# A change to a kernel

A Trainium2 kernel in Tile for eight cores. Each change is traced through the code before it is run; then its result is given, and at the end why.

## The inputs

From the reference program:

~~~python
kernel_name = 'mk_sandwich_d1_jaxref_r2_a9e720'
_drawn_inputs = setup_float32
def setup_float32(seed: int=0):
    np.random.seed(seed)
    _w = jnp.asarray
    def _L0_attn_setup():
        import jax, jax.numpy as jnp
        import numpy as np
        H = 16
        W = 128
        NEG = -1000000000.0
        key = jax.random.key(0)
        k1, k2 = jax.random.split(key)
        x = jax.random.normal(k1, (4, 2048, 512), dtype=jnp.float32)
        w_qkv = jax.random.normal(k2, (512, 1536), dtype=jnp.float32) * 0.02
        return {'x': x, 'w_qkv': w_qkv}
    _L0_attn_in = _L0_attn_setup()
    def _L0_ffn_setup():
        import jax, jax.numpy as jnp
        import numpy as np
        B, S, H, F, E = (8, 1024, 512, 2048, 8)
        INIT_LAMBDA = 0.2
        key = jax.random.key(0)
        ks = jax.random.split(key, 12)
        std = 0.02
        return {'hidden_states': jax.random.normal(ks[0], (B, S, H), jnp.float32), 'gate_w1': jax.random.normal(ks[1], (H, H), jnp.float32) * 0.01, 'gate_b1': jnp.zeros((H,), jnp.float32), 'gate_w2': jax.random.normal(ks[2], (E, H), jnp.float32) * 0.01, 'gate_b2': jnp.full((E,), INIT_LAMBDA, jnp.float32), 'W1': jax.random.normal(ks[3], (F, H), jnp.float32) * std, 'b1': jax.random.normal(ks[4], (F,), jnp.float32) * std, 'W2': jax.random.normal(ks[5], (H, F), jnp.float32) * std, 'b2': jax.random.normal(ks[6], (H,), jnp.float32) * std, 'TW1': jax.random.normal(ks[7], (E, F, H), jnp.float32) * std, 'Tb1': jax.random.normal(ks[8], (E, F), jnp.float32) * std, 'TW2': jax.random.normal(ks[9], (E, H, F), jnp.float32) * std, 'Tb2': jax.random.normal(ks[10], (E, H), jnp.float32) * std}
    _L0_ffn_in = _L0_ffn_setup()
    _d = {'L0_attn_x': _L0_attn_in['x'], 'L0_attn_w_qkv': _L0_attn_in['w_qkv'], 'L0_ffn_gate_w1': _L0_ffn_in['gate_w1'], 'L0_ffn_gate_b1': _L0_ffn_in['gate_b1'], 'L0_ffn_gate_w2': _L0_ffn_in['gate_w2'], 'L0_ffn_gate_b2': _L0_ffn_in['gate_b2'], 'L0_ffn_W1': _L0_ffn_in['W1'], 'L0_ffn_b1': _L0_ffn_in['b1'], 'L0_ffn_W2': _L0_ffn_in['W2'], 'L0_ffn_b2': _L0_ffn_in['b2'], 'L0_ffn_TW1': _L0_ffn_in['TW1'], 'L0_ffn_Tb1': _L0_ffn_in['Tb1'], 'L0_ffn_TW2': _L0_ffn_in['TW2'], 'L0_ffn_Tb2': _L0_ffn_in['Tb2']}
    _x0 = _d['L0_attn_x']
    _d['L0_attn_x'] = jax.random.normal(jax.random.fold_in(jax.random.key(0), 1), (4, 2048, 512), dtype=_x0.dtype)
    del _x0
    return _d
def setup_float32(seed=0):
    import zlib
    import numpy as np
    out = dict(_drawn_inputs(seed))
    spreads = {'L0_ffn_gate_b1': (0.0, 0.737), 'L0_ffn_gate_b2': (0.20000000298023224, 0.2)}
    factors = {'L0_ffn_gate_w1': 3.548, 'L0_ffn_Tb1': 4.153, 'L0_ffn_Tb2': 2.72}
    for name, (base, spread) in spreads.items():
        noise = np.random.default_rng([zlib.crc32(name.encode()), seed]).standard_normal(out[name].shape)
        drawn = base * np.exp(spread * noise) if base else spread * noise
        out[name] = jnp.asarray(drawn.astype(out[name].dtype))
    for name, factor in factors.items():
        out[name] = (out[name] * factor).astype(out[name].dtype)
    return out
def setup_inputs():
    return {k: jnp.asarray(v).astype(jnp.bfloat16) for k, v in setup_float32(0).items()}
~~~

## The kernel

This version passes the check below.

~~~python
from concourse import bass, mybir
from concourse.masks import make_identity
import concourse.tile as tile
BF = mybir.dt.bfloat16
F32 = mybir.dt.float32
ACT = mybir.ActivationFunctionType
ALU = mybir.AluOpType
AX = mybir.AxisListType
from concourse.libnrt import PhysicalAddress, get_dma_mask_from_physical, logical_to_physical_core_id
EPS = 1e-5
def phys_core(arm, rank):
    return logical_to_physical_core_id(arm.logical - arm.logical % 8 + rank, arm.node_id_4 & 1, trn_type="TRN2")
def input_shard_spec():
    c8 = ("core_a", "core_b", "hbm")
    return {
        "L0_attn_x": (("core_a", "core_b"), None, None),
        "L0_ffn_W1": (c8, None),
        "L0_ffn_W2": (None, c8),
        "L0_ffn_TW1": (None, c8, None),
        "L0_ffn_TW2": (None, None, c8),
    }
def kernel(tc, ins, outs):
    nc = tc.nc
    out = outs[0]
    x = ins["L0_attn_x"]
    P = 128
    SC = 32 ** -0.5
    ET = mybir.EngineType
    PE, AC, DV, PL = ET.PE, ET.Activation, ET.DVE, ET.Pool
    from contextlib import ExitStack
    with ExitStack() as es:
        pp = es.enter_context(tc.tile_pool(name="persist", bufs=1))
        big = es.enter_context(tc.tile_pool(name="big", bufs=2))
        psS = es.enter_context(tc.tile_pool(name="psS", bufs=2, space=bass.MemoryType.PSUM))
        psM = es.enter_context(tc.tile_pool(name="psM", bufs=2, space=bass.MemoryType.PSUM))
        psV = es.enter_context(tc.tile_pool(name="psV", bufs=2, space=bass.MemoryType.PSUM))
        sm = es.enter_context(tc.tile_pool(name="small", bufs=6))
        wk = es.enter_context(tc.tile_pool(name="work", bufs=2))
        W1r = pp.tile([P, 2, 8, 4, 128], BF, name="W1r")
        W2r = pp.tile([P, 2, 8, 512], BF, name="W2r")
        wq = W1r[:].rearrange("p a r k f -> p (a r k f)")[:, 0:6144].rearrange("p (k n) -> p k n", k=4)
        gw1n = W2r[:, 0, 0:4, :]
        pid = nc.sync.partition_id()
        half = pid % 2
        x1 = pp.tile([P, 9, 512], BF, name="x1")
        wv = ins["L0_attn_w_qkv"][:, :].rearrange("(k p) n -> p k n", p=P)
        for k in range(2):
            nc.scalar.dma_start(out=wq[:, k, 0:1024], in_=wv[:, k, 0:1024])
        for j in range(9):
            off = (half * (15 - 2 * j) + j) * 128
            nc.sync.dma_start(out=x1[:, j], in_=x[0, bass.ds(off, 128), :])
            if j == 2:
                for k in range(2, 4):
                    nc.sync.dma_start(out=wq[:, k, 0:1024], in_=wv[:, k, 0:1024])
            if j == 5:
                nc.sync.dma_start(out=wq[:, :, 1024:1536], in_=wv[:, :, 1024:1536])
        nc.sync.dma_start(out=gw1n, in_=ins["L0_ffn_gate_w1"][:, :].rearrange("(k p) n -> p k n", p=P))
        w2n = pp.tile([8, 512], BF, name="w2n")
        nc.sync.dma_start(out=w2n[:], in_=ins["L0_ffn_gate_w2"][:, :])
        b2c = pp.tile([8, 1], BF, name="b2c")
        nc.sync.dma_start(out=b2c[:], in_=ins["L0_ffn_gate_b2"][:].rearrange("(p o) -> p o", o=1))
        bn = pp.tile([4, 128], BF, name="bn")
        nc.sync.dma_start(out=bn[:], in_=ins["L0_ffn_gate_b1"][:].rearrange("(a b) -> a b", b=128))
        tb1 = pp.tile([9, 2048], BF, name="tb1")
        nc.sync.dma_start(out=tb1[0:8], in_=ins["L0_ffn_Tb1"][:, :])
        nc.sync.dma_start(out=tb1[8:9], in_=ins["L0_ffn_b1"][:].rearrange("(a b) -> a b", a=1))
        tb2 = pp.tile([9, 512], BF, name="tb2")
        nc.sync.dma_start(out=tb2[0:8], in_=ins["L0_ffn_Tb2"][:, :])
        nc.sync.dma_start(out=tb2[8:9], in_=ins["L0_ffn_b2"][:].rearrange("(a b) -> a b", a=1))
        tw1 = big.tile([P, 16, 512], BF, tag="big", name="tw1")
        tw2 = big.tile([P, 32, 256], BF, tag="big", name="tw2")
        w1n = pp.tile([P, 2, 512], BF, name="w1n")
        w2m = pp.tile([P, 4, 256], BF, name="w2m")
        nc.sync.dma_start(out=w1n[:], in_=ins["L0_ffn_W1"][:, :].rearrange("(k p) n -> p k n", p=P))
        nc.sync.dma_start(out=w2m[:], in_=ins["L0_ffn_W2"][:, :].rearrange("(k p) n -> p k n", p=P))
        for e in range(8):
            nc.sync.dma_start(out=tw1[16 * e:16 * e + 16], in_=ins["L0_ffn_TW1"][e].rearrange("(g f) h -> f g h", f=16))
        for e in range(8):
            nc.sync.dma_start(out=tw2[16 * e:16 * e + 16], in_=ins["L0_ffn_TW2"][e].rearrange("(g h) f -> h g f", h=16))
        ident = pp.tile([P, P], BF, name="ident")
        make_identity(nc, ident[:])
        nhalf = pp.tile([P, 1], F32, name="nhalf")
        nc.gpsimd.memset(nhalf[:], -0.5)
        gmask = pp.tile([P, 16], F32, name="gmask")
        ex8 = pp.tile([8, 8, 16], BF, name="ex8")
        gw1T = pp.tile([P, 4, 512], BF, name="gw1T")
        w2rep = pp.tile([P, 4, P], BF, name="w2rep")
        gb1 = pp.tile([P, 4], F32, name="gb1")
        gb1n = pp.tile([P, 4], F32, name="gb1n")
        xh2T = pp.tile([P, 4, 1024], BF, name="xh2T")
        hp = pp.tile([P, 4, 5], F32, name="hp")
        hs = pp.tile([P, 4], BF, name="hs")
        hsf = pp.tile([P, 4], F32, name="hsf")
        hsall = pp.tile([P, 8, 4], BF, name="hsall")
        ri = pp.tile([P, 8, 16], F32, name="ri")
        idr = ident[:].unsqueeze(1).broadcast_to([P, 4, 128])
        def mm_tile(shape, dt):
            return psM.tile(shape, dt, tag="mm", name="mm")
        def prep_T(k):
            pt = mm_tile([P, 512], BF)
            for o in range(4):
                nc.tensor.transpose(pt[:, o * 128:(o + 1) * 128], gw1n[:, o, k * 128:(k + 1) * 128], ident[:])
            nc.vector.tensor_copy(out=gw1T[:, k], in_=pt[:])
        def prep_misc():
            nc.vector.tensor_reduce(out=gmask[:], in_=ident[:].rearrange("p (e f) -> p f e", f=16), axis=AX.X, op=ALU.add)
            nc.vector.tensor_copy(out=ex8[:], in_=ident[0:8, 0:8].unsqueeze(2).broadcast_to([8, 8, 16]))
            e8 = ex8[:].rearrange("p a b -> p (a b)")
            pw = mm_tile([P, 4, 128], F32)
            for ob in range(4):
                nc.tensor.matmul(pw[:, ob], w2n[:, ob * 128:(ob + 1) * 128], e8, start=True, stop=True)
            nc.vector.tensor_scalar_mul(out=w2rep[:], in0=pw[:], scalar1=1.0 / 2048)
            pb = mm_tile([P, 4], BF)
            nc.tensor.transpose(pb[:], bn[:], ident[0:4, 0:4])
            nc.vector.tensor_copy(out=gb1[:], in_=pb[:])
            nc.vector.tensor_scalar_mul(out=gb1n[:], in0=gb1[:], scalar1=-1.0)
            nc.gpsimd.memset(hp[:, 0:2, 4:5], 0.0)
            nc.vector.tensor_scalar_mul(out=hp[:, 2:4, 4:5], in0=gb1[:, 2:4].unsqueeze(2), scalar1=128.0)
        def ln_stats(src):
            st = sm.tile([P, 6], F32, tag="bnst", name="bnst")
            nc.vector.bn_stats(out=st[:], in_=src)
            ag = sm.tile([P, 2], F32, tag="bnag", name="bnag")
            nc.vector.bn_aggr(out=ag[:], in_=st[:])
            ve = sm.tile([P, 1], F32, tag="ve", name="ve")
            nc.vector.tensor_scalar_add(out=ve[:], in0=ag[:, 1:2], scalar1=EPS)
            rs = sm.tile([P, 1], F32, tag="rs", name="rs")
            nc.gpsimd.tensor_tensor(out=rs[:], in0=ve[:], in1=nhalf[:, 0:1], op=ALU.pow)
            return ag[:, 0:1], rs[:]
        def ln_apply(dst, src, m, rs):
            nc.vector.tensor_scalar(out=dst, in0=src, scalar1=m, scalar2=rs, op0=ALU.subtract, op1=ALU.mult)
        with tc.tile_pool(name="attn", bufs=1) as pa, tc.manual_schedule(engines={PE, AC, DV, PL}):
            QT = pa.tile([P, 4, 1024], BF, name="QT")
            KT = pa.tile([P, 4, 1152], BF, name="KT")
            V = pa.tile([P, 9, 16, 33], BF, name="V")
            nc.gpsimd.memset(V[:, :, :, 32:33], 1.0)
            xT = [pa.tile([P, 4, 384], BF, name=f"xT{c}") for c in range(3)]
            xh = {}
            blk = {}
            dmy = sm.tile([1, 8], F32, tag="dmy", name="dmy")
            st1 = {}
            def As(w):
                st1[w] = ln_stats(x1[:, w])
            def Ap(w):
                xh[w] = wk.tile([P, 512], BF, tag="xh", bufs=4, name="xh")
                ln_apply(xh[w][:], x1[:, w], *st1[w])
            def T(w):
                c, i = divmod(w, 3)
                pt = mm_tile([P, 4, 128], BF)
                for k in range(4):
                    nc.tensor.transpose(pt[:, k], xh[w][:, k * 128:(k + 1) * 128], ident[:])
                (nc.scalar.copy if c == 0 else nc.vector.tensor_copy)(out=xT[c][:, :, i * 128:(i + 1) * 128], in_=pt[:])
            def QK(c, g, which):
                dst, col = ((QT, 0), (KT, 512))[which]
                n = 384 if (c < 2 or which) else 256
                ps = mm_tile([P, 512], F32)
                for k in range(4):
                    nc.tensor.matmul(ps[:, :n], wq[:, k, col + g * 128:col + (g + 1) * 128], xT[c][:, k, :n], start=(k == 0), stop=(k == 3))
                e = nc.scalar.copy if (c == 0 and which) else nc.vector.tensor_copy
                e(out=dst[:, g, c * 384:c * 384 + n], in_=ps[:, :n])
            def VV(w):
                c, i = divmod(w, 3)
                ps = mm_tile([P, 512], F32)
                for k in range(4):
                    nc.tensor.matmul(ps[:], xT[c][:, k, i * 128:(i + 1) * 128], wq[:, k, 1024:1536], start=(k == 0), stop=(k == 3))
                nc.scalar.copy(out=V[:, w, :, 0:32], in_=ps[:].rearrange("p (h e) -> p h e", e=32))
            def s_tiles():
                t = [psS.tile([P, 1024], F32, tag="sc", name="sc") for _ in range(2)]
                return t, [pa.tile([P, 1024], BF, tag="PT", bufs=22, name="PT") for _ in range(2)]
            def s_exp(ps, pt):
                for a, b in zip(ps, pt):
                    nc.scalar.activation(out=b[:], in_=a[:], func=ACT.Exp, scale=SC)
            def D1(w, gp):
                q0 = max(w - 1, 0)
                ps, pt = s_tiles()
                for gg in range(2):
                    for r in range(4):
                        g, o = gp * 2 + gg, (r % 2) * 512 + gg * 256
                        nc.tensor.matmul(ps[r // 2][:, o:o + 256], KT[r * 32:r * 32 + 32, g, w * 128:(w + 1) * 128], QT[r * 32:r * 32 + 32, g, q0 * 128:q0 * 128 + 256], start=True, stop=True)
                        for q in range(2):
                            blk[(w, q0 + q, g * 4 + r)] = pt[r // 2][:, o + q * 128:o + (q + 1) * 128]
                s_exp(ps, pt)
            def D2(w, n):
                ps, pt = s_tiles()
                for g in range(4):
                    for r in range(4):
                        o = (r % 2) * 512 + g * 128
                        nc.tensor.matmul(ps[r // 2][:, o:o + 128], KT[r * 32:r * 32 + 32, g, w * 128:(w + 1) * 128], QT[r * 32:r * 32 + 32, g, n * 128:(n + 1) * 128], start=True, stop=True)
                        blk[(w, n, g * 4 + r)] = pt[r // 2][:, o:o + 128]
                s_exp(ps, pt)
            att = {}
            xh2 = {}
            def PV(n, hf):
                ks = [w for w in (n - 1, n, n + 1) if w >= 0]
                if hf == 0:
                    att[n] = wk.tile([P, 512], BF, tag="att", bufs=3, name="att")
                ps = psV.tile([P, 8, 33], F32, tag="pv", name="pv")
                for hh in range(8):
                    h = hf * 8 + hh
                    for w in ks:
                        nc.tensor.matmul(ps[:, hh], blk[(w, n, h)], V[:, w, h], start=(w == ks[0]), stop=(w == ks[-1]))
                r = ri[:, n, hf * 8:hf * 8 + 8]
                nc.vector.reciprocal(out=r, in_=ps[:, :, 32])
                nc.vector.tensor_tensor(out=att[n][:, hf * 256:(hf + 1) * 256].rearrange("p (h e) -> p h e", e=32), in0=ps[:, :, 0:32], in1=r.unsqueeze(2).broadcast_to([P, 8, 32]), op=ALU.mult)
            st2 = {}
            def L1(n):
                st2[n] = ln_stats(att[n][:])
            def L2(n):
                y = wk.tile([P, 512], BF, tag="y", name="y")
                ln_apply(y[:], att[n][:], *st2[n])
                nc.vector.tensor_tensor(out=x1[:, n], in0=x1[:, n], in1=y[:], op=ALU.add)
                st2[n] = ln_stats(x1[:, n])
            def L3(n):
                xh2[n] = wk.tile([P, 512], BF, tag="xh2", name="xh2")
                ln_apply(xh2[n][:], x1[:, n], *st2[n])
            def T3(n):
                pt = mm_tile([P, 4, 128], BF)
                for k in range(4):
                    nc.tensor.transpose(pt[:, k], xh2[n][:, k * 128:(k + 1) * 128], ident[:])
                nc.vector.tensor_copy(out=xh2T[:, :, n * 128:(n + 1) * 128], in_=pt[:])
            def G(c, o):
                t0, n = ((0, 384), (384, 384), (768, 128), (896, 128))[c]
                ps = psS.tile([P, 384], F32, tag="sc", name="gps") if o % 2 and (c, o) != (0, 1) else mm_tile([P, 384], F32)
                for k in range(4):
                    nc.tensor.matmul(ps[:, :n], gw1T[:, k, o * 128:(o + 1) * 128], xh2T[:, k, t0:t0 + n], start=(k == 0), stop=(k == 3))
                gj = wk.tile([P, 384], BF, tag="gj", name="gj")
                if c == 3 and o >= 2:
                    nc.vector.tensor_scalar(out=gj[:, :n], in0=ps[:, :n], scalar1=gb1n[:, o:o + 1], scalar2=0.0, op0=ALU.max, op1=ALU.add, accum_out=hp[:, o, c:c + 1])
                else:
                    nc.scalar.activation(out=gj[:, :n], in_=ps[:, :n], func=ACT.Relu, bias=gb1[:, o:o + 1], accum_out=hp[:, o, c:c + 1])
            def DG(w):
                nc.scalar.activation(out=dmy[:], in_=gb1[0:1, 0:1].broadcast_to([1, 8]), func=ACT.Gelu_apprx_tanh)
            env = dict(As=As, Ap=Ap, L1=L1, L2=L2, L3=L3, DG=DG, T=T, QK=QK, VV=VV, D1=D1, D2=D2, PV=PV, T3=T3, G=G, PT_=prep_T, PM=prep_misc)
            def run(text):
                for tok in text.split():
                    name, *a = tok.split(":")
                    if name == "QKb":
                        c, g = map(int, a)
                        QK(c, g, 0)
                        QK(c, g, 1)
                    else:
                        env[name](*map(int, a))
            run("""
            As:0 As:1 Ap:0 T:0 As:2 Ap:1 T:1 Ap:2 T:2 QKb:0:0 QKb:0:1 As:3
            D1:0:0 As:4 QKb:0:2 Ap:3 QKb:0:3
            D1:0:1 Ap:4 T:3 VV:0 As:5 T:4
            D1:1:0 VV:1 Ap:5 T:5 QK:1:0:0 As:6
            D1:1:1 VV:2 Ap:6 QK:1:1:0 As:7
            D2:1:2 QK:1:2:0 QK:1:3:0 PV:0:0 Ap:7
            D1:2:0 PV:0:1 As:8 QK:1:0:1 L1:0
            D1:2:1 QK:1:1:1 Ap:8 QK:1:2:1 L2:0
            D2:2:3 QK:1:3:1 PV:1:0 PV:1:1 L3:0
            D1:3:0 L1:1 VV:3 T:6 T:7
            D1:3:1 L2:1 T3:0 VV:4 T:8
            D2:3:4 L3:1 PV:2:0 PV:2:1 PM
            D1:4:0 L1:2 QK:2:0:0 QK:2:1:0 VV:5
            D1:4:1 L2:2 T3:1 QK:2:2:0 QK:2:3:0 QK:2:0:1
            D2:4:5 L3:2 PV:3:0 PV:3:1 PT_:0
            D1:5:0 L1:3 QK:2:1:1 QK:2:2:1 T3:2 PT_:1
            D1:5:1 L2:3 QK:2:3:1 VV:6
            D2:5:6 L3:3 PV:4:0 PV:4:1
            D1:6:0 L1:4 VV:7 T3:3 PT_:2
            D1:6:1 L2:4 VV:8 PT_:3
            D2:6:7 L3:4 PV:5:0 PV:5:1
            D2:8:7 L1:5 T3:4 G:0:0 G:0:1
            D1:7:0 L2:5 PV:6:0 PV:7:0
            D1:7:1 L3:5 T3:5 PV:6:1 L1:6 PV:7:1 L1:7 DG:0
            L2:6 G:0:2 G:0:3 L2:7 G:1:0 L3:6 G:1:1 G:1:2 T3:6 G:1:3 L3:7 G:2:0 G:2:1
            G:2:2 G:2:3 T3:7 G:3:0 G:3:2 G:3:1 G:3:3
            """)
            nc.vector.tensor_reduce(out=hsf[:], in_=hp[:], axis=AX.X, op=ALU.add)
            nc.vector.tensor_copy(out=hs[:], in_=hsf[:])
        with tc.tile_pool(name="ffn", bufs=1) as pf:
            with tc.collective(replica_groups=[list(range(8))], shared_outs=[hsall[:], W1r[:], W2r[:]], sems=5) as cc:
                s = cc.sems
                inc = cc.remote_dma_broadcast_einops(hsall[:], hs[:], remote_sem=s[0], repeat="R p f -> S p R f")
                cc.wait_inc(s[0], inc, acquire=[hsall[:]])
                def m_tile(wt, fb, u):
                    if fb == 0:
                        ps = psS.tile([P, 2, 4, 128], F32, tag="sc", name="mg")
                        hbs = [(u * 2 + i, ps[:, i]) for i in range(2)]
                    elif u == 0:
                        hbs = [(i, psV.tile([P, 4, 128], F32, tag="pv", name="mg")[:]) for i in range(2)]
                    else:
                        hbs = [(2 + i, psM.tile([P, 4, 128], F32, tag="mm", name="mg")[:]) for i in range(2)]
                    for hb, ps in hbs:
                        lhs = w1n[:, fb, hb * 128:(hb + 1) * 128] if wt == 0 else w2m[:, hb, fb * 128:(fb + 1) * 128]
                        nc.tensor.matmul(ps, lhs, idr, start=True, stop=False)
                    return hbs
                def m_add(wt, fb, hbs, S):
                    for hb, ps in hbs:
                        for q in range(8):
                            lhs = tw1[:, fb * 8 + q, hb * 128:(hb + 1) * 128] if wt == 0 else tw2[:, hb * 8 + q, fb * 128:(fb + 1) * 128]
                            nc.tensor.matmul(ps[:, :, q * 16:(q + 1) * 16], lhs, G[:], start=False, stop=(q == 7))
                        (nc.vector.tensor_copy if hb == 1 else nc.scalar.copy)(out=S[:, :, 0, hb], in_=ps)
                        nc.vector.tensor_copy(out=S[:, :, 1, hb], in_=S[:, :, 0, hb])
                def m_send(wt, fb, S):
                    dst = (W1r[:, fb].rearrange("p r k f -> p r (k f)"), W2r[:, fb])[wt]
                    sem = s[1 + wt * 2 + fb]
                    inc = cc.remote_dma_broadcast_einops(dst, S[:].rearrange("p b t k f -> p (b t) (k f)"), remote_sem=sem, rearrange="R P S F -> S P R F")
                    cc.wait_inc(sem, inc, acquire=[dst])
                with tc.manual_schedule(engines={PE, AC, DV}):
                    t00 = [m_tile(0, 0, u) for u in range(2)]
                    t01 = [m_tile(0, 1, 0)]
                    pg = psM.tile([P, 4], F32, tag="mm", name="pg")
                    nc.tensor.matmul(pg[:], ex8[:].rearrange("p a b -> p (a b)"), b2c[:].broadcast_to([8, 4]), start=True, stop=False)
                    hv = hsall[:].rearrange("p (b t) o -> p t o b", t=2)
                    for t in range(2):
                        for ob in range(4):
                            nc.tensor.matmul(pg[:], w2rep[:, ob], hv[:, t, ob], start=False, stop=(t == 1 and ob == 3))
                    G = pp.tile([P, 4, 16], BF, name="G")
                    nc.vector.tensor_tensor(out=G[:], in0=gmask[:].unsqueeze(1).broadcast_to([P, 4, 16]), in1=pg[:].unsqueeze(2).broadcast_to([P, 4, 16]), op=ALU.mult)
                    go = pp.tile([9, P], BF, name="go")
                    nc.gpsimd.memset(go[:], 1.0)
                    vb = nc.vector.partition_id() // 2
                    S00 = pf.tile([P, 4, 2, 4, 128], BF, tag="S", bufs=2, name="S")
                    for hbs in t00:
                        m_add(0, 0, hbs, S00)
                    m_send(0, 0, S00)
                    t01.append(m_tile(0, 1, 1))
                    S01 = pf.tile([P, 4, 2, 4, 128], BF, tag="S", bufs=2, name="S")
                    for hbs in t01:
                        m_add(0, 1, hbs, S01)
                    m_send(0, 1, S01)
                    t10 = [m_tile(1, 0, u) for u in range(2)]
                    S10 = pf.tile([P, 4, 2, 4, 128], BF, tag="S", bufs=2, name="S")
                    for hbs in t10:
                        m_add(1, 0, hbs, S10)
                    m_send(1, 0, S10)
                    pg8 = psM.tile([8, 4], F32, tag="mm", name="pg8")
                    nc.tensor.matmul(pg8[:], ident[0:8, 0:8], b2c[:].broadcast_to([8, 4]), start=True, stop=False)
                    for t in range(2):
                        for ob in range(4):
                            nc.tensor.matmul(pg8[:], w2rep[:, ob].rearrange("p (e f) -> p f e", f=16)[:, 0], hv[:, t, ob], start=False, stop=(t == 1 and ob == 3))
                    g8 = pp.tile([8, 4], F32, name="g8")
                    nc.vector.tensor_copy(out=g8[:], in_=pg8[:])
                    nc.vector.tensor_copy(out=go[0:8, :], in_=g8[:, bass.ds(vb, 1)].broadcast_to([8, P]))
                    pmb = psM.tile([P, 16], F32, tag="mm", name="pmb")
                    for fb in range(16):
                        nc.tensor.matmul(pmb[:, fb:fb + 1], tb1[:, fb * 128:(fb + 1) * 128], go[:, 0:1], start=True, stop=True)
                    mb1 = pp.tile([P, 16], F32, name="mb1")
                    nc.vector.tensor_copy(out=mb1[:], in_=pmb[:])
                    t11 = [m_tile(1, 1, u) for u in range(2)]
                    S11 = pf.tile([P, 4, 2, 4, 128], BF, tag="S", bufs=2, name="S")
                    for hbs in t11:
                        m_add(1, 1, hbs, S11)
                    m_send(1, 1, S11)
            stage = pf.tile([P, 8, 8, 512], BF, name="stage")
            with tc.collective(replica_groups=[list(range(8))], shared_outs=[stage[:]], sems=8) as cc, tc.manual_schedule(engines={PE}):
                s = cc.sems
                uT = [big.tile([P, 16, 512], BF, tag="big", name="uT") for _ in range(2)]
                n1 = 0
                for fb in range(2):
                    for c in range(2):
                        for R in range(8):
                            if n1 % 2 == 0:
                                ps = psS.tile([P, 512], F32, tag="sc", name="u")
                            else:
                                ps = psM.tile([P, 512], F32, tag="mm", name="u")
                            n1 += 1
                            for k in range(4):
                                nc.tensor.matmul(ps[:], W1r[:, fb, R, k], xh2T[:, k, c * 512:(c + 1) * 512], start=(k == 0), stop=(k == 3))
                            nc.scalar.activation(out=uT[c][:, fb * 8 + R], in_=ps[:], func=ACT.Gelu_apprx_tanh, bias=mb1[:, R * 2 + fb:R * 2 + fb + 1])
                for j in range(8):
                    c, t = divmod(j, 4)
                    ps = psV.tile([P, 512], F32, tag="pv", name="o")
                    nc.tensor.matmul(ps[:], go[:], tb2[:], start=True, stop=False)
                    for fb in range(2):
                        for R in range(8):
                            nc.tensor.matmul(ps[:], uT[c][:, fb * 8 + R, t * 128:(t + 1) * 128], W2r[:, fb, R], start=False, stop=(fb == 1 and R == 7))
                    m, rs = ln_stats(ps[:])
                    y = wk.tile([P, 512], BF, tag="y", name="y")
                    ln_apply(y[:], ps[:], m, rs)
                    ot = stage[:, j, 0]
                    nc.vector.tensor_tensor(out=ot, in0=x1[:, j], in1=y[:], op=ALU.add)
                    for arm in tc.SwitchCoreId([mybir.EngineType.Pool, mybir.EngineType.SP], n=256):
                        rank = arm.logical % 8
                        src = phys_core(arm, rank)
                        dst = phys_core(arm, 0)
                        pa = PhysicalAddress.from_phys(dst)
                        if rank:
                            cc.remote_dma(stage[:, j, rank], ot, remote_sem=s[j], pid=pa.pnc, routing_id=pa.rid, dma_engine_mask=get_dma_mask_from_physical(src, dst))
                        else:
                            if j == 0:
                                cc.wait_entry_barrier(synchronizes=[])
                            n = sum(bin(get_dma_mask_from_physical(phys_core(arm, r), dst)).count("1") for r in range(1, 8))
                            cc.wait_inc(s[j], n, acquire=[stage[:, j]])
                            for t2 in range(2):
                                jj = 15 - j if t2 else j
                                nc.sync.dma_start(out=out[:, jj * 128:(jj + 1) * 128, :].rearrange("b p f -> p b f"), in_=stage[:, j].rearrange("p (b t) f -> p t b f", t=2)[:, t2])
~~~

## The check

Each version is built for the chip and then run in the instruction-level simulator with its race detector on. The run must end, and the outputs must be finite and agree with the reference within bounds. A version can fail by a data race, a semaphore race, a deadlock, NaN or inf, wrong values, a read of memory that it has not written, or a refusal by the build. The simulator fills memory that was never written with NaN and refuses most reads of bytes that still belong to an earlier tile. Tile gives a tile its slot at its first write; tiles of one tag take their slots in the order in which the code first writes them, while other ready work may be reordered; a deadlock over slots is found when the kernel is built.

## Change 1, to the kernel above

~~~diff
--- before.py
+++ after.py
@@ -31,15 +31,15 @@
     with ExitStack() as es:
         pp = es.enter_context(tc.tile_pool(name="persist", bufs=1))
         big = es.enter_context(tc.tile_pool(name="big", bufs=2))
-        psS = es.enter_context(tc.tile_pool(name="psS", bufs=2, space=bass.MemoryType.PSUM))
-        psM = es.enter_context(tc.tile_pool(name="psM", bufs=2, space=bass.MemoryType.PSUM))
-        psV = es.enter_context(tc.tile_pool(name="psV", bufs=2, space=bass.MemoryType.PSUM))
         sm = es.enter_context(tc.tile_pool(name="small", bufs=6))
         wk = es.enter_context(tc.tile_pool(name="work", bufs=2))
         W1r = pp.tile([P, 2, 8, 4, 128], BF, name="W1r")
         W2r = pp.tile([P, 2, 8, 512], BF, name="W2r")
         wq = W1r[:].rearrange("p a r k f -> p (a r k f)")[:, 0:6144].rearrange("p (k n) -> p k n", k=4)
         gw1n = W2r[:, 0, 0:4, :]
+        pst = ExitStack()
+        psS = pst.enter_context(tc.tile_pool(name="psS", bufs=2, space=bass.MemoryType.PSUM))
+        psM = pst.enter_context(tc.tile_pool(name="psM", bufs=4, space=bass.MemoryType.PSUM))
         pid = nc.sync.partition_id()
         half = pid % 2
         x1 = pp.tile([P, 9, 512], BF, name="x1")
@@ -88,7 +88,7 @@
         gb1 = pp.tile([P, 4], F32, name="gb1")
         gb1n = pp.tile([P, 4], F32, name="gb1n")
         xh2T = pp.tile([P, 4, 1024], BF, name="xh2T")
-        hp = pp.tile([P, 4, 5], F32, name="hp")
+        hp = pp.tile([P, 4, 6], F32, name="hp")
         hs = pp.tile([P, 4], BF, name="hs")
         hsf = pp.tile([P, 4], F32, name="hsf")
         hsall = pp.tile([P, 8, 4], BF, name="hsall")
@@ -118,15 +118,20 @@
         def ln_stats(src):
             st = sm.tile([P, 6], F32, tag="bnst", name="bnst")
             nc.vector.bn_stats(out=st[:], in_=src)
+            return ln_rest(st[:])
+        def ln_rest(st):
             ag = sm.tile([P, 2], F32, tag="bnag", name="bnag")
-            nc.vector.bn_aggr(out=ag[:], in_=st[:])
+            nc.vector.bn_aggr(out=ag[:], in_=st)
             ve = sm.tile([P, 1], F32, tag="ve", name="ve")
             nc.vector.tensor_scalar_add(out=ve[:], in0=ag[:, 1:2], scalar1=EPS)
             rs = sm.tile([P, 1], F32, tag="rs", name="rs")
             nc.gpsimd.tensor_tensor(out=rs[:], in0=ve[:], in1=nhalf[:, 0:1], op=ALU.pow)
             return ag[:, 0:1], rs[:]
-        def ln_apply(dst, src, m, rs):
-            nc.vector.tensor_scalar(out=dst, in0=src, scalar1=m, scalar2=rs, op0=ALU.subtract, op1=ALU.mult)
+        def ln_apply(dst, src, m, rs, eng=nc.vector):
+            eng.tensor_scalar(out=dst, in0=src, scalar1=m, scalar2=rs, op0=ALU.subtract, op1=ALU.mult)
+        warm = mm_tile([P, 4, 128], F32)
+        for _ in range(12):
+            nc.tensor.matmul(warm[:], ident[:], idr, start=True, stop=True)
         with tc.tile_pool(name="attn", bufs=1) as pa, tc.manual_schedule(engines={PE, AC, DV, PL}):
             QT = pa.tile([P, 4, 1024], BF, name="QT")
             KT = pa.tile([P, 4, 1152], BF, name="KT")
@@ -141,7 +146,7 @@
                 st1[w] = ln_stats(x1[:, w])
             def Ap(w):
                 xh[w] = wk.tile([P, 512], BF, tag="xh", bufs=4, name="xh")
-                ln_apply(xh[w][:], x1[:, w], *st1[w])
+                ln_apply(xh[w][:], x1[:, w], *st1[w], eng=nc.gpsimd if w >= 6 else nc.vector)
             def T(w):
                 c, i = divmod(w, 3)
                 pt = mm_tile([P, 4, 128], BF)
@@ -192,7 +197,7 @@
                 ks = [w for w in (n - 1, n, n + 1) if w >= 0]
                 if hf == 0:
                     att[n] = wk.tile([P, 512], BF, tag="att", bufs=3, name="att")
-                ps = psV.tile([P, 8, 33], F32, tag="pv", name="pv")
+                ps = mm_tile([P, 8, 33], F32)
                 for hh in range(8):
                     h = hf * 8 + hh
                     for w in ks:
@@ -203,10 +208,20 @@
             st2 = {}
             def L1(n):
                 st2[n] = ln_stats(att[n][:])
+            half_st = {}
+            def LH(n, hf):
+                if hf == 0:
+                    half_st[n] = sm.tile([P, 2, 6], F32, tag="bnst2", name="bnst2")
+                nc.vector.bn_stats(out=half_st[n][:, hf], in_=att[n][:, hf * 256:(hf + 1) * 256])
+                if hf == 1:
+                    st2[n] = ln_rest(half_st[n][:])
             def L2(n):
                 y = wk.tile([P, 512], BF, tag="y", name="y")
                 ln_apply(y[:], att[n][:], *st2[n])
-                nc.vector.tensor_tensor(out=x1[:, n], in0=x1[:, n], in1=y[:], op=ALU.add)
+                (nc.gpsimd if n < 5 else nc.vector).tensor_tensor(out=x1[:, n], in0=x1[:, n], in1=y[:], op=ALU.add)
+                if n >= 5:
+                    st2[n] = ln_stats(x1[:, n])
+            def LS(n):
                 st2[n] = ln_stats(x1[:, n])
             def L3(n):
                 xh2[n] = wk.tile([P, 512], BF, tag="xh2", name="xh2")
@@ -215,20 +230,28 @@
                 pt = mm_tile([P, 4, 128], BF)
                 for k in range(4):
                     nc.tensor.transpose(pt[:, k], xh2[n][:, k * 128:(k + 1) * 128], ident[:])
-                nc.vector.tensor_copy(out=xh2T[:, :, n * 128:(n + 1) * 128], in_=pt[:])
+                if n < 7:
+                    nc.vector.tensor_copy(out=xh2T[:, :, n * 128:(n + 1) * 128], in_=pt[:])
+                else:
+                    nc.vector.tensor_copy(out=xh2T[:, 0:2, n * 128:(n + 1) * 128], in_=pt[:, 0:2])
+                    nc.scalar.copy(out=xh2T[:, 2:4, n * 128:(n + 1) * 128], in_=pt[:, 2:4])
+            def HS(_):
+                nc.vector.tensor_copy(out=hp[:, :, 3:4], in_=hp[:, :, 4:5])
+                nc.vector.tensor_reduce(out=hsf[:], in_=hp[:, :, 0:4], axis=AX.X, op=ALU.add)
+            gcol = (0, 1, 2, 5)
             def G(c, o):
                 t0, n = ((0, 384), (384, 384), (768, 128), (896, 128))[c]
-                ps = psS.tile([P, 384], F32, tag="sc", name="gps") if o % 2 and (c, o) != (0, 1) else mm_tile([P, 384], F32)
+                ps = mm_tile([P, 384], F32)
                 for k in range(4):
                     nc.tensor.matmul(ps[:, :n], gw1T[:, k, o * 128:(o + 1) * 128], xh2T[:, k, t0:t0 + n], start=(k == 0), stop=(k == 3))
                 gj = wk.tile([P, 384], BF, tag="gj", name="gj")
                 if c == 3 and o >= 2:
-                    nc.vector.tensor_scalar(out=gj[:, :n], in0=ps[:, :n], scalar1=gb1n[:, o:o + 1], scalar2=0.0, op0=ALU.max, op1=ALU.add, accum_out=hp[:, o, c:c + 1])
+                    nc.vector.tensor_scalar(out=gj[:, :n], in0=ps[:, :n], scalar1=gb1n[:, o:o + 1], scalar2=0.0, op0=ALU.max, op1=ALU.add, accum_out=hp[:, o, gcol[c]:gcol[c] + 1])
                 else:
-                    nc.scalar.activation(out=gj[:, :n], in_=ps[:, :n], func=ACT.Relu, bias=gb1[:, o:o + 1], accum_out=hp[:, o, c:c + 1])
+                    nc.scalar.activation(out=gj[:, :n], in_=ps[:, :n], func=ACT.Relu, bias=gb1[:, o:o + 1], accum_out=hp[:, o, gcol[c]:gcol[c] + 1])
             def DG(w):
                 nc.scalar.activation(out=dmy[:], in_=gb1[0:1, 0:1].broadcast_to([1, 8]), func=ACT.Gelu_apprx_tanh)
-            env = dict(As=As, Ap=Ap, L1=L1, L2=L2, L3=L3, DG=DG, T=T, QK=QK, VV=VV, D1=D1, D2=D2, PV=PV, T3=T3, G=G, PT_=prep_T, PM=prep_misc)
+            env = dict(As=As, Ap=Ap, L1=L1, LH=LH, HS=HS, L2=L2, L3=L3, LS=LS, DG=DG, T=T, QK=QK, VV=VV, D1=D1, D2=D2, PV=PV, T3=T3, G=G, PT_=prep_T, PM=prep_misc)
             def run(text):
                 for tok in text.split():
                     name, *a = tok.split(":")
@@ -241,66 +264,65 @@
             run("""
             As:0 As:1 Ap:0 T:0 As:2 Ap:1 T:1 Ap:2 T:2 QKb:0:0 QKb:0:1 As:3
             D1:0:0 As:4 QKb:0:2 Ap:3 QKb:0:3
-            D1:0:1 Ap:4 T:3 VV:0 As:5 T:4
-            D1:1:0 VV:1 Ap:5 T:5 QK:1:0:0 As:6
-            D1:1:1 VV:2 Ap:6 QK:1:1:0 As:7
-            D2:1:2 QK:1:2:0 QK:1:3:0 PV:0:0 Ap:7
-            D1:2:0 PV:0:1 As:8 QK:1:0:1 L1:0
-            D1:2:1 QK:1:1:1 Ap:8 QK:1:2:1 L2:0
-            D2:2:3 QK:1:3:1 PV:1:0 PV:1:1 L3:0
-            D1:3:0 L1:1 VV:3 T:6 T:7
-            D1:3:1 L2:1 T3:0 VV:4 T:8
-            D2:3:4 L3:1 PV:2:0 PV:2:1 PM
-            D1:4:0 L1:2 QK:2:0:0 QK:2:1:0 VV:5
-            D1:4:1 L2:2 T3:1 QK:2:2:0 QK:2:3:0 QK:2:0:1
-            D2:4:5 L3:2 PV:3:0 PV:3:1 PT_:0
-            D1:5:0 L1:3 QK:2:1:1 QK:2:2:1 T3:2 PT_:1
-            D1:5:1 L2:3 QK:2:3:1 VV:6
-            D2:5:6 L3:3 PV:4:0 PV:4:1
-            D1:6:0 L1:4 VV:7 T3:3 PT_:2
-            D1:6:1 L2:4 VV:8 PT_:3
-            D2:6:7 L3:4 PV:5:0 PV:5:1
-            D2:8:7 L1:5 T3:4 G:0:0 G:0:1
-            D1:7:0 L2:5 PV:6:0 PV:7:0
-            D1:7:1 L3:5 T3:5 PV:6:1 L1:6 PV:7:1 L1:7 DG:0
-            L2:6 G:0:2 G:0:3 L2:7 G:1:0 L3:6 G:1:1 G:1:2 T3:6 G:1:3 L3:7 G:2:0 G:2:1
-            G:2:2 G:2:3 T3:7 G:3:0 G:3:2 G:3:1 G:3:3
+            D1:0:1 Ap:4 As:5 VV:0 T:3 T:4
+            D1:1:0 VV:1 Ap:5 T:5 QK:1:0:0 As:6 Ap:6
+            D1:1:1 VV:2 QK:1:1:0 As:7 Ap:7
+            D2:1:2 QK:1:2:0 QK:1:3:0 PV:0:0 As:8 Ap:8
+            D1:2:0 PV:0:1 QK:1:0:1 L1:0
+            D1:2:1 QK:1:1:1 QK:1:2:1 L2:0 T:6
+            D2:2:3 PV:1:0 PV:1:1 QK:1:3:1 LS:0
+            D1:3:0 L1:1 T:7 T:8 VV:3
+            D1:3:1 L3:0 L2:1 VV:4 T3:0
+            D2:3:4 PV:2:0 PV:2:1 LS:1 PM
+            D1:4:0 L1:2 QK:2:0:0 QK:2:1:0 L3:1 VV:5
+            D1:4:1 L2:2 QK:2:2:0 QK:2:3:0 T3:1 QK:2:0:1
+            D2:4:5 PV:3:0 PV:3:1 LS:2 PT_:0
+            D1:5:0 L1:3 QK:2:1:1 L3:2 QK:2:2:1 PT_:1
+            D1:5:1 L2:3 T3:2 QK:2:3:1 VV:6
+            D2:5:6 PV:4:0 PV:4:1 LS:3
+            D1:6:0 L1:4 VV:7 PT_:2 L3:3
+            D1:6:1 L2:4 VV:8 T3:3 PT_:3
+            D1:7:0 LS:4 PV:5:0 PV:5:1
+            D1:7:1 L1:5 PV:6:0 L3:4
+            D2:6:7 PV:6:1 L2:5 T3:4 L1:6
+            D2:8:7 L3:5 G:0:0 G:0:1 L2:6 T3:5 DG:0 G:0:2
+            PV:7:0 LH:7:0 PV:7:1 LH:7:1 L3:6 G:0:3 T3:6 G:1:0 G:1:1 L2:7 G:1:2 G:1:3 G:2:0 G:2:1 L3:7
+            G:2:2 G:2:3 HS:0 T3:7 G:3:0 G:3:2 G:3:1 G:3:3
             """)
-            nc.vector.tensor_reduce(out=hsf[:], in_=hp[:], axis=AX.X, op=ALU.add)
-            nc.vector.tensor_copy(out=hs[:], in_=hsf[:])
-        with tc.tile_pool(name="ffn", bufs=1) as pf:
+            nc.vector.tensor_tensor(out=hs[:], in0=hsf[:], in1=hp[:, :, 5], op=ALU.add)
+        pst.close()
+        with tc.tile_pool(name="ffn", bufs=1) as pf, tc.tile_pool(name="psF", bufs=8, space=bass.MemoryType.PSUM, reuse_waits="tile") as psF:
+            stage = pf.tile([P, 8, 8, 512], BF, name="stage")
+            def f_tile(shape, dt=F32):
+                return psF.tile(shape, dt, tag="f", name="f")
+            def s_buf(i):
+                return stage[:, 4 + i].rearrange("p (b t) (k f) -> p b t k f", t=2, k=4)
             with tc.collective(replica_groups=[list(range(8))], shared_outs=[hsall[:], W1r[:], W2r[:]], sems=5) as cc:
                 s = cc.sems
                 inc = cc.remote_dma_broadcast_einops(hsall[:], hs[:], remote_sem=s[0], repeat="R p f -> S p R f")
                 cc.wait_inc(s[0], inc, acquire=[hsall[:]])
                 def m_tile(wt, fb, u):
-                    if fb == 0:
-                        ps = psS.tile([P, 2, 4, 128], F32, tag="sc", name="mg")
-                        hbs = [(u * 2 + i, ps[:, i]) for i in range(2)]
-                    elif u == 0:
-                        hbs = [(i, psV.tile([P, 4, 128], F32, tag="pv", name="mg")[:]) for i in range(2)]
-                    else:
-                        hbs = [(2 + i, psM.tile([P, 4, 128], F32, tag="mm", name="mg")[:]) for i in range(2)]
+                    hbs = [(u * 2 + i, f_tile([P, 4, 128])) for i in range(2)]
                     for hb, ps in hbs:
                         lhs = w1n[:, fb, hb * 128:(hb + 1) * 128] if wt == 0 else w2m[:, hb, fb * 128:(fb + 1) * 128]
-                        nc.tensor.matmul(ps, lhs, idr, start=True, stop=False)
+                        nc.tensor.matmul(ps[:], lhs, idr, start=True, stop=False)
                     return hbs
                 def m_add(wt, fb, hbs, S):
                     for hb, ps in hbs:
                         for q in range(8):
                             lhs = tw1[:, fb * 8 + q, hb * 128:(hb + 1) * 128] if wt == 0 else tw2[:, hb * 8 + q, fb * 128:(fb + 1) * 128]
                             nc.tensor.matmul(ps[:, :, q * 16:(q + 1) * 16], lhs, G[:], start=False, stop=(q == 7))
-                        (nc.vector.tensor_copy if hb == 1 else nc.scalar.copy)(out=S[:, :, 0, hb], in_=ps)
+                        (nc.vector.tensor_copy if hb == 1 else nc.scalar.copy)(out=S[:, :, 0, hb], in_=ps[:])
                         nc.vector.tensor_copy(out=S[:, :, 1, hb], in_=S[:, :, 0, hb])
                 def m_send(wt, fb, S):
                     dst = (W1r[:, fb].rearrange("p r k f -> p r (k f)"), W2r[:, fb])[wt]
                     sem = s[1 + wt * 2 + fb]
-                    inc = cc.remote_dma_broadcast_einops(dst, S[:].rearrange("p b t k f -> p (b t) (k f)"), remote_sem=sem, rearrange="R P S F -> S P R F")
+                    inc = cc.remote_dma_broadcast_einops(dst, S.rearrange("p b t k f -> p (b t) (k f)"), remote_sem=sem, rearrange="R P S F -> S P R F")
                     cc.wait_inc(sem, inc, acquire=[dst])
                 with tc.manual_schedule(engines={PE, AC, DV}):
+                    pg = f_tile([P, 4])
                     t00 = [m_tile(0, 0, u) for u in range(2)]
                     t01 = [m_tile(0, 1, 0)]
-                    pg = psM.tile([P, 4], F32, tag="mm", name="pg")
                     nc.tensor.matmul(pg[:], ex8[:].rearrange("p a b -> p (a b)"), b2c[:].broadcast_to([8, 4]), start=True, stop=False)
                     hv = hsall[:].rearrange("p (b t) o -> p t o b", t=2)
                     for t in range(2):
@@ -311,21 +333,21 @@
                     go = pp.tile([9, P], BF, name="go")
                     nc.gpsimd.memset(go[:], 1.0)
                     vb = nc.vector.partition_id() // 2
-                    S00 = pf.tile([P, 4, 2, 4, 128], BF, tag="S", bufs=2, name="S")
+                    S00 = s_buf(0)
                     for hbs in t00:
                         m_add(0, 0, hbs, S00)
                     m_send(0, 0, S00)
                     t01.append(m_tile(0, 1, 1))
-                    S01 = pf.tile([P, 4, 2, 4, 128], BF, tag="S", bufs=2, name="S")
+                    S01 = s_buf(1)
                     for hbs in t01:
                         m_add(0, 1, hbs, S01)
                     m_send(0, 1, S01)
                     t10 = [m_tile(1, 0, u) for u in range(2)]
-                    S10 = pf.tile([P, 4, 2, 4, 128], BF, tag="S", bufs=2, name="S")
+                    S10 = s_buf(2)
                     for hbs in t10:
                         m_add(1, 0, hbs, S10)
                     m_send(1, 0, S10)
-                    pg8 = psM.tile([8, 4], F32, tag="mm", name="pg8")
+                    pg8 = f_tile([8, 4])
                     nc.tensor.matmul(pg8[:], ident[0:8, 0:8], b2c[:].broadcast_to([8, 4]), start=True, stop=False)
                     for t in range(2):
                         for ob in range(4):
@@ -333,35 +355,29 @@
                     g8 = pp.tile([8, 4], F32, name="g8")
                     nc.vector.tensor_copy(out=g8[:], in_=pg8[:])
                     nc.vector.tensor_copy(out=go[0:8, :], in_=g8[:, bass.ds(vb, 1)].broadcast_to([8, P]))
-                    pmb = psM.tile([P, 16], F32, tag="mm", name="pmb")
+                    pmb = f_tile([P, 16])
                     for fb in range(16):
                         nc.tensor.matmul(pmb[:, fb:fb + 1], tb1[:, fb * 128:(fb + 1) * 128], go[:, 0:1], start=True, stop=True)
                     mb1 = pp.tile([P, 16], F32, name="mb1")
                     nc.vector.tensor_copy(out=mb1[:], in_=pmb[:])
                     t11 = [m_tile(1, 1, u) for u in range(2)]
-                    S11 = pf.tile([P, 4, 2, 4, 128], BF, tag="S", bufs=2, name="S")
+                    S11 = s_buf(3)
                     for hbs in t11:
                         m_add(1, 1, hbs, S11)
                     m_send(1, 1, S11)
-            stage = pf.tile([P, 8, 8, 512], BF, name="stage")
             with tc.collective(replica_groups=[list(range(8))], shared_outs=[stage[:]], sems=8) as cc, tc.manual_schedule(engines={PE}):
                 s = cc.sems
                 uT = [big.tile([P, 16, 512], BF, tag="big", name="uT") for _ in range(2)]
-                n1 = 0
                 for fb in range(2):
                     for c in range(2):
                         for R in range(8):
-                            if n1 % 2 == 0:
-                                ps = psS.tile([P, 512], F32, tag="sc", name="u")
-                            else:
-                                ps = psM.tile([P, 512], F32, tag="mm", name="u")
-                            n1 += 1
+                            ps = f_tile([P, 512])
                             for k in range(4):
                                 nc.tensor.matmul(ps[:], W1r[:, fb, R, k], xh2T[:, k, c * 512:(c + 1) * 512], start=(k == 0), stop=(k == 3))
                             nc.scalar.activation(out=uT[c][:, fb * 8 + R], in_=ps[:], func=ACT.Gelu_apprx_tanh, bias=mb1[:, R * 2 + fb:R * 2 + fb + 1])
                 for j in range(8):
                     c, t = divmod(j, 4)
-                    ps = psV.tile([P, 512], F32, tag="pv", name="o")
+                    ps = f_tile([P, 512])
                     nc.tensor.matmul(ps[:], go[:], tb2[:], start=True, stop=False)
                     for fb in range(2):
                         for R in range(8):
~~~

### Trace

1. Hunks in order.
   - PSUM pools: `psS` (2), `psM` (2 to 4) open in `pst`; `psV` is gone.
   - `hp` goes from 5 to 6 columns.
   - `ln_rest` is split out of `ln_stats`; `ln_apply` gains `eng`; twelve `warm` matmuls use tag mm.
   - `Ap` for w >= 6 moves to Pool. `PV` uses `mm_tile`.
   - New `LH`, `LS`, `HS`; `L2` adds on Pool for n < 5; `T3(7)` is evacuated by two engines; `G` uses `gcol` and tag mm.
   - The token list is reordered; the final sum becomes one `tensor_tensor`.
   - `pst.close()`, then `psF` with 8 slots; `stage` is allocated early and S00..S11 become `stage[:, 4..7]`. All later PSUM tiles use tag f.

2. PSUM space. `psS` is 2 x [P,1024] F32 = 4 banks and `psM` is 4 x 1 bank, 8 in all. `psF` has 8 one-bank slots, opened after `pst.close()`. `pa` closes before `pst`, so the nesting is last-in first-out. PV's [P,8,33] F32 is 1056 bytes, within one bank. All eight banks fit both times.

3. `warm`. `ident` is written by `make_identity`, and `idr` is bound before `mm_tile` is called. The output [P,4,128] F32 is 2048 bytes, one bank, start=True each time. Nobody reads it, and its slot frees after the last matmul.

4. Statistics tiles, `bufs=6`, tags bnag, ve and rs. Allocations: As0..As8 are 1..9, L1:0 10, LS:0 11, L1:1 12, LS:1 13, L1:2 14, LS:2 15, L1:3 16, LS:3 17, L1:4 18, LS:4 19, L1:5 20, L2:5 21, L1:6 22, L2:6 23, LH:7 24, L2:7 25. Does number i come after the last reader of i-6? As6 (7) follows Ap:0; LS:0 (11) follows Ap:4; LS:1 (13) follows Ap:6; LS:3 (17) needs L3:0, printed in row D1:3:1; L2:7 (25) needs L3:4, in row D1:7:1. The others hold too. No program-order cycle.

5. The work tiles. `xh` has 4: Ap:7 needs T:3 and Ap:8 needs T:4, both in row D1:0:1. `att` has 3: PV:3:0 needs L2:0, PV:6:0 needs L2:3, PV:7:0 needs L2:4, all earlier. `xh2` has 2: L3:2 (row D1:5:0) needs T3:0 (row D1:3:1); L3:5 needs T3:3; L3:7 needs T3:5. All earlier.

6. PT has 22 slots, two per D call; counting as if the calls reused slots in order, call i needs the readers of call i-11, and that is enough if the readers of all calls before that one are done too. Calls 12.. are D1:4:0, D1:4:1, D2:4:5, D1:5:0, D1:5:1, D2:5:6, D1:6:0, D1:6:1, D1:7:0, D1:7:1, D2:6:7, D2:8:7. Call 12 needs D1:0:0, read by PV:0:0 and PV:1:0, before it. Call 16 needs D2:1:2, read by PV:2. Call 19 needs D2:2:3, read by PV:3. Call 22, D2:6:7, needs D2:3:4, read by PV:4 in row D2:5:6. Call 23 needs D1:4:0, read by PV:3:0 and PV:4:0. The reorder stays inside 22.

7. Are reads placed after their writes? QK:1:0:0 needs T:3..T:5, and T:5 stands before it in its row. D1:3:1 needs KT for g=3 from QK:1:3:1, moved to the end of row D2:2:3, still earlier. D1:6:1 needs QK:2:3:1, in row D1:5:1. PV:5 needs D1:6, D2:4:5 and VV:6. PV:6:0 needs D1:7:0 (done) and VV:7; PV:6:1 needs D1:7:1. PV:7 needs D2:6:7, D2:8:7 and VV:8. G:1 covers columns 384..767 and needs T3:3..5; T3:5 precedes G:1:0. G:2 follows T3:6 and G:3 follows T3:7. Each holds.

8. `L2`/`LS`. For n < 5 the chain is L2:n, LS:n, L3:n: L2:0 (D1:2:1), LS:0 (D2:2:3), L3:0 (D1:3:1); L2:4 (D1:6:1), LS:4 (D1:7:0), L3:4 (D1:7:1). `st2[n]` therefore holds the statistics of the sum when L3 takes it. For n >= 5, L2 itself calls `ln_stats`.

9. Pool operands. `x1`, `y`, `xh`, `ag` and `rs` are all SBUF, so the rule that GpSimd cannot touch PSUM is kept. The scalars `m` and `rs` are both F32 [P,1]. The Trainium skill warns that consecutive Pool instructions are not a barrier between cores, but each core reads only its own partitions here, and Tile emits the waits.

10. `LH`. `half_st` is [P,2,6]; `bn_stats` fills row 0 after PV:7:0 and row 1 after PV:7:1; `bn_aggr` combines two groups of 256 values, equal in weight to one group of 512. L2:7 comes after both. The builder's acceptance of the 3-D input is not printed.

11. `hp`. Columns 0, 1, 2 come from G:0..G:2, all twelve before `HS:0`. Column 4 comes from `PM`. HS copies 4 to 3 and reduces 0:4. G:3 writes column 5 through `gcol`. The last line adds `hsf` and `hp[:, :, 5]`, both [P,4]. Terms: c0+c1+c2+bias+c3, as before; no column is read unwritten, and the reduction stays F32.

12. `T3(7)`: VectorE reads `pt[:, 0:2]` and ScalarE `pt[:, 2:4]` of one bank. The Trainium skill's PSUM page says even read against read on one bank and quadrant raises a collision. Both accesses are to one tile, and Tile serialises same-bank pairs of two engines within a tensor. The destinations are disjoint. This costs time, not correctness.

13. `psF` first writes: t00 takes 1-4, t01[0] 5-6, `pg` 7 (called first, first written here), t01[1] 8-9, t10 10-13, pg8 14, pmb 15, t11 16-19. Tile 9 finds the slot of `pg` free, since G reads it earlier. Tiles 10-13 find the slots of tiles 1-4 free, read by `m_add(0, 0, ...)`. 14 and 15 find the slots of 5 and 6 free, read by `m_add(0, 1, ...)`. 19 needs 11, read by the t10 pass. Then u and o tiles each have all their readers before the tile eight later. No slot cycle. Each accumulating tile has its own bank, so no start=True clears another group.

14. S in `stage`. `stage[:, 4 + i]` is [8,512] per partition; (b t)=4x2 and (k f)=4x128 match. `m_add` fills t=0 and t=1 for all four hb, so the send reads only written bytes. The ffn pool shrinks by the two 8 KiB S slots.

15. Can a peer's `cc.remote_dma(stage[:, j, rank], ...)` for j = 4..7 land on core 0 while core 0 still broadcasts from that block? A peer's o matmul needs `W2r[:, 1, 0]` from core 0, which proves only the copy sent to that peer. What closes it is `shared_outs=[stage[:]]` on the second collective: the entry signal of core 0 covers `stage` after its earlier accesses, the same dependence that the first collective needs for W1r and W2r, which alias `wq` and `gw1n`. The signal code is not printed. The local `ot = stage[:, j, 0]` write is an ordinary write after a DMA read, which Tile orders.

16. `reuse_waits="tile"` names a builder option not printed. Bank reuse between `psM`/`psS` and `psF` still needs the old readers, whose dependencies Tile holds.

17. Weighing: no step ends in a fault. The riskiest new access is the remote write into `stage[:, 4..7]` over the send buffers, closed by `shared_outs=[stage[:]]`. The forecast is a pass, with remaining doubt on that signal and the pool option.

Verdict before the run: it passes the check (chance of passing: 82 in 100).

### Result

The version passed the check.

## Why change 1 passed

A near version read memory that it had not written, or went out of bounds:

~~~text
concourse.bass_interp.WorkerFailure: Worker process crashed during simulation: 1 (exit code 1), 2 (exit code 1), 3 (exit code 1), 4 (exit code 1), 5 (exit code 1), 6 (exit code 1), 7 (exit code 1), 8 (exit code 1)
Worker 1 raised RuntimeError: Attempt to read data for sbuf tensor xT1_208 (id: 36) accessed memory that's partially uninitialized
(The other workers' errors are in this exception's `raised`, and on stderr.)
~~~

From that version to this one:

~~~diff
--- before.py
+++ after.py
@@ -266,5 +266,5 @@
             D1:0:0 As:4 QKb:0:2 Ap:3 QKb:0:3
             D1:0:1 Ap:4 As:5 VV:0 T:3 T:4
-            D1:1:0 VV:1 Ap:5 QK:1:0:0 As:6 Ap:6 T:5
+            D1:1:0 VV:1 Ap:5 T:5 QK:1:0:0 As:6 Ap:6
             D1:1:1 VV:2 QK:1:1:0 As:7 Ap:7
             D2:1:2 QK:1:2:0 QK:1:3:0 PV:0:0 As:8 Ap:8
~~~

The easiest place to break is the reordered token list. `QK(1, g, which)` always uses n = 384 and reads all of `xT[1][:, k, :n]`. Those columns are filled by three separate calls, `T:3`, `T:4` and `T:5`, each writing 128 of them.

In the passing row, `D1:1:0 VV:1 Ap:5 T:5 QK:1:0:0 As:6 Ap:6`, `T:5` stands before `QK:1:0:0`, and `T:3 T:4` stand in the row above, so all 384 columns are written first.

The near version had `QK:1:0:0 As:6 Ap:6 T:5`. The matmul came first in program order, with columns 256 to 383 of `xT1` unwritten. The message fits exactly: "sbuf tensor xT1_208" is "partially uninitialized". Tile draws a read's dependency only to a write already traced, so it gave `QK:1:0:0` no wait for `T:5` in that order. This rule is inferred; the order and the unwritten columns are read from the code and the message.

The other first reads also hold: `QK:2:0:0` follows `T:6`, `T:7 T:8`; `G:1:0` follows `T3:5`; `HS:0` follows the twelve G calls of c = 0 to 2 and `PM`; PV:7 follows `D1:7:0`, `D1:7:1`, `D2:6:7` and `D2:8:7`.

On a chip. No chip run of this version is shown, and a pass in the simulator leaves that open.

The trace in hindsight. The forecast was right. Step 7 decided it: "QK:1:0:0 needs T:3..T:5, and T:5 stands before it in its row", the very order the near version lacked.

Step 6 counts right in "Call 16 needs D2:1:2, read by PV:2": by its own i-11 count call 16 (`D1:5:1`) is paired with call 5, which is `D2:1:2`, and `D2(1, 2)` fills window 1 for block 2, which PV:2 reads. Step 7's wording "moved to the end of row D2:2:3" is off by one token, since `LS:0` stands last in that row, and the order it needs holds.

Step 15 leaned on entry-signal code that is not printed, and steps 10 and 16 left `bn_aggr`'s 3-D input and `reuse_waits="tile"` open; the pass settles these for the check only.

To carry over. When reordering calls in a hand-scheduled list, expand each consumer's full slice and confirm that every call writing a part of it stands earlier in program order.
